# A change to a kernel

A Trainium2 kernel in raw Bass. Each change is traced through the code before it is run; then its result is given, and at the end why.

## The inputs

The reference program's inputs, by name, type and shape:

~~~text
x: float32 [16, 128, 256]
ctx_2048: float32 [16, 128, 256]
mask_BxS2_bk0: bool [16, 128]
L0_ffn_router_w: float32 [256, 16]
L0_ffn_router_b: float32 [16]
L0_ffn_expert_w: float32 [256, 256]
L0_ffn_expert_b: float32 [256]
L1_ffn_w_r: float32 [256]
L1_ffn_b_r: float32 []
L1_ffn_w1: float32 [256, 1024]
L1_ffn_b1: float32 [1024]
L1_ffn_w2: float32 [1024, 256]
L1_ffn_b2: float32 [256]
~~~

## The kernel

This version passes the check below. Parts that the changes do not touch are left out, as marked.

~~~python
from contextlib import ExitStack
import concourse.bass as bass
from concourse import mybir
F32 = mybir.dt.float32
BF16 = mybir.dt.bfloat16
I32 = mybir.dt.int32
U8 = mybir.dt.uint8
ALU = mybir.AluOpType
ACT = mybir.ActivationFunctionType
AX = mybir.AxisListType
P = 128
NB = 16
D = 256
NH = 8
C = P // NH
Q = 32
NU = NB // 2
STEPS = 2 * NH
NE = 16
KE = NB * P // NE
KT = P // 2
DF = 4 * D
NF = DF // P
NG = 4
EPS = 1e-5
MASKED = -1e30
SLOTS = 3
QROWS = 6 * C
SROWS = QROWS + 2
DIGITS = 15
DIGITS_A_TURN = 5
def build_program(nc, x, ctx_2048, mask, router_w, router_b, expert_w, expert_b,
                  w_r, b_r, w1, b1, w2, b2, out):
    with ExitStack() as stack:
        def sb(name, shape, dt=F32):
            return stack.enter_context(nc.sbuf_tensor(name, shape, dt))
        def bank(name):
            return stack.enter_context(nc.psum_tensor(name, [P, 512], F32))
        def sem(name):
            return stack.enter_context(nc.semaphore(name))
        q_parts_dram = nc.dram_tensor("q_parts_dram", (NU, 3, C, NH, 2 * D), BF16, kind="Internal").ap()
        k_parts_dram = nc.dram_tensor("k_parts_dram", (NU, 3, C, NH, 2 * D), BF16, kind="Internal").ap()
        xs = sb("xs", [P, NB, D])
        ctx = sb("ctx", [P, NB, D])
        ctx_stage = sb("ctx_stage", [P, 2, D])
# ... lines 46 to 59 left out
        qn = sb("qn", [P, 2, D])
        q_rest = sb("q_rest", [P, 2 * D])
        q_parts = sb("q_parts", [P, 3, 2 * D], BF16)
        k_rest = sb("k_rest", [P, 2 * D])
        k_parts = sb("k_parts", [P, 3, 2 * D], BF16)
        row_max = sb("row_max", [P, 2, 2, NH])
        neg_max = sb("neg_max", [NH, 2, 2, D], BF16)
        low = sb("low", [P, 1])
        high = sb("high", [P, 1])
# ... lines 69 to 106 left out
        trial = sb("trial", [P, 2, 3], I32)
        thr = sb("thr", [P, 1], I32)
        cand = sb("cand", [P, 3], I32)
        taken = sb("taken", [P, 1], I32)
# ... lines 111 to 121 left out
        mask_u8 = sb("mask_u8", [P, NB, P], U8)
        mask_bias = sb("mask_bias", [1, NB, P], BF16)
        valid = sb("valid", [P, NB])
# ... lines 125 to 156 left out
        score_bank = [bank("score_bank0"), bank("score_bank1")]
# ... lines 158 to 176 left out
        def is_first(u):
            return isinstance(u, int) and u == 0
        def is_n(u, n):
            return isinstance(u, int) and u == n
        def wait_apart(eng, semaphore, value):
            eng.wait_ge(semaphore, value)
            eng.sem_inc(s["passed"], 1)
        @block.sync
        def _(sp):
            x_rows = x.rearrange("b c n -> c b n")
            ctx_rows = ctx_2048.rearrange("b c n -> c b n")
            def load_stage(u):
                if not is_first(u):
                    sp.wait_ge(s["ctx_t"], u)
                    sp.wait_ge(s["k_split"], u)
                    sp.wait_ge(s["q_split"], u)
                sp.dma_start(ctx_stage[:, :, :], ctx_rows[:, bass.ds(2 * u, 2), :]).then_inc(s["staged"], 16)
                sp.dma_start(x_stage[:, :, :], x_rows[:, bass.ds(2 * u, 2), :]).then_inc(s["staged"], 16)
            def write_k_parts(u):
                sp.wait_ge(s["k_split"], u + 1)
                for part in range(3):
                    sp.dma_start(k_parts_dram[u, part].rearrange("d h n -> h d n"),
                                 k_parts[:, part, :]).then_inc(s["parts_written"], 16)
            def write_q_parts(u):
                sp.wait_ge(s["q_split"], u + 1)
                for part in range(3):
                    sp.dma_start(q_parts_dram[u, part].rearrange("d h n -> h d n"),
                                 q_parts[:, part, :]).then_inc(s["parts_written"], 16)
            def load_stacks(u, reused):
# ... lines 206 to 209 left out
                if reused:
                    wait_apart(sp, s["scorest_ready"], STEPS * (u - SLOTS + 1))
                k_rows = k_parts_dram[u].rearrange("p d h n -> (p d) (h n)")
                q_rows = q_parts_dram[u].rearrange("p d h n -> p d (h n)")
# ... lines 214 to 222 left out
            def load_neg_max(u, i):
                wait_apart(sp, s["neg_done"], 2 * u + i + 1)
                for part in range(2):
                    sp.dma_start(q_stack[QROWS + part:QROWS + part + 1, u % SLOTS, :, i, :],
                                 neg_max[:, i, part, :]).then_inc(neg_loaded[i], 16)
            def load_small():
                for half in range(2):
                    sp.dma_start(wr_moving[:, half, 0:D], expert_w[half * P:(half + 1) * P, :]).then_inc(s["w_small"], 16)
                    sp.dma_start(wr_moving[:, half, D:D + NE], router_w[half * P:(half + 1) * P, :]).then_inc(s["w_small"], 16)
                for dst, row in ((eb_rows[:, 0:D], expert_b), (eb_rows[:, D:D + NE], router_b),
                                 (wr_rows[:, :], w_r), (b2_rows[:, :], b2)):
                    sp.dma_start(dst, row.rearrange("(a n) -> a n", a=1).to_broadcast([P, row.shape[0]])).then_inc(s["w_small"], 16)
                sp.dma_start(br_rows[:, :], b_r.to_broadcast([P, 1])).then_inc(s["w_small"], 16)
                with nc.allow_non_contiguous_dma(reason="1024 single biases, one per partition and block"):
                    sp.dma_start(b1s[:, :], b1.rearrange("(k p) -> p k", p=P)).then_inc(s["w_big"], 16)
            load_stage(0)
            sp.dma_start(mask_u8[:, :, :], mask.rearrange("(a b) m -> a b m", a=1).to_broadcast([P, NB, P])).then_inc(s["mask_loaded"], 16)
            sp.wait_ge(s["ones_done"], 1)
            sp.dma_start(k_stack[QROWS:SROWS].rearrange("p s h b n -> p (s h) (b n)"),
# ... lines 242 to 253 left out
            def unit(u, more_stage, more_parts, more_max, reused):
                load_neg_max(u, 1)
                if more_parts:
                    write_k_parts(u + 2)
                    write_q_parts(u + 2)
                    if more_stage:
                        load_stage(u + 3)
                    load_stacks(u + 2, reused)
                if more_max:
                    load_neg_max(u + 1, 0)
# ... lines 264 to 269 left out
            unit(NU - 1, False, False, False, True)
            sp.wait_ge(s["scorest_ready"], STEPS * NU)
            sp.dma_start(w1s, w1.rearrange("(k p) f -> p k f", p=P)).then_inc(s["w_big"], 16)
            sp.dma_start(w2s, w2.rearrange("(k p) f -> p k f", p=P)).then_inc(s["w_big"], 16)
            def store(t):
                sp.wait_ge(s["f_out"], 2 * t + 2)
                sp.dma_start(out.rearrange("b t n -> t b n")[:, bass.ds(2 * t, 2), :],
                             out_rows[:, bass.ds(2 * t, 2), :]).then_inc(s["out_stored"], 16)
# ... lines 278 to 281 left out
        def _(pool):
# ... lines 283 to 286 left out
            def rest_k(u):
                wait_apart(pool, s["k_high"], u + 1)
                pool.tensor_tensor(k_rest[:, :], ctx_stage[:, :, :].rearrange("p b n -> p (b n)"), k_parts[:, 0, :],
                                   ALU.subtract).then_inc(s["k_rest"], 1)
            def low_k(u):
                wait_apart(pool, s["k_mid"], u + 1)
                pool.tensor_tensor(k_parts[:, 2, :], k_rest[:, :], k_parts[:, 1, :], ALU.subtract).then_inc(s["k_split"], 1)
            def rest_q(u):
                wait_apart(pool, s["q_high"], u + 1)
                pool.tensor_tensor(q_rest[:, :], qn[:, :, :].rearrange("p b n -> p (b n)"), q_parts[:, 0, :],
                                   ALU.subtract).then_inc(s["q_rest"], 1)
            def low_q(u):
                wait_apart(pool, s["q_mid"], u + 1)
                pool.tensor_tensor(q_parts[:, 2, :], q_rest[:, :], q_parts[:, 1, :], ALU.subtract).then_inc(s["q_split"], 1)
            def inverse_root(dst, variance, work, factor, known, summed, ready, n):
                wait_apart(pool, s[known], n + 1)
                pool.tensor_scalar(work, variance, EPS, factor, ALU.add, ALU.mult).then_inc(s[summed], 1)
                wait_apart(pool, s[summed], n + 1)
                pool.tensor_tensor(dst, work, minus_half[:, 0:dst.shape[1]], ALU.pow).then_inc(s[ready], 1)
            def root_q(u):
                inverse_root(rstd_q[:, :], mv0[:, :, 1], var16[:, :], float(C), "stats_q", "var_q", "root_q", u)
            def root_rows(b, i):
                inverse_root(rstd[:, i:i + 1], mv[:, i, 1:2], var_eps[:, i:i + 1], 1.0, "stats1", "var1", "root1", b)
            def keep_rows(rows, b, i):
                pool.tensor_copy(xs[:, b, :], rows[:, i, :]).then_inc(s["kept"], 1)
            def fill_values(b, u, i, first):
                if not first:
                    pool.wait_ge(s["pv_done"], NH * (b - 1))
                wait_apart(pool, s["vt_done"], u + 1)
                for odd in range(2):
                    from_ = vt[:, b, :, :].rearrange("p k (q o c) -> p k q o c", q=NH // 2, o=2)[:, :, :, odd, :]
                    ins = pool.tensor_copy(values_ones[:, i, :, :, odd, odd * C:odd * C + C], from_)
                ins.then_inc(s["values_ready"], 1)
# ... lines 320 to 323 left out
            root_q(2)
            def unit(u, first, parts, more_parts, last):
                if parts:
                    low_k(u + 2)
                    rest_q(u + 2)
                fill_values(2 * u + 1, u, 1, first)
                if parts:
                    low_q(u + 2)
                if not first:
                    root_rows(2 * u - 1, 1)
                    keep_rows(x_new, 2 * u - 1, 1)
                if not last:
                    fill_values(2 * u + 2, u + 1, 0, False)
                root_rows(2 * u, 0)
                keep_rows(x_new, 2 * u, 0)
                if more_parts:
                    rest_k(u + 3)
                    root_q(u + 3)
# ... lines 342 to 349 left out
            def c_roots(t):
                for i in range(2):
                    inverse_root(rstd[:, i:i + 1], mv[:, i, 1:2], var_eps[:, i:i + 1], 1.0,
                                 "c_stats", "c_var", "c_root", 2 * t + i)
# ... lines 354 to 374 left out
        def _(dve):
# ... lines 376 to 380 left out
            k = [0]
            def link(ins):
                k[0] += 1
                ins.then_inc(s["consts_done"], 1)
                dve.wait_ge(s["consts_done"], k[0])
            dve.tensor_copy(free_f[:, :], free_i[:, :])
            link(dve.tensor_copy(part_f[:, :], part_i[:, :]))
            dve.tensor_scalar(ident[:, :], free_f[:, :], part_f[:, 0:1], None, ALU.is_equal).then_inc(s["ident_done"], 1)
            dve.wait_ge(s["ident_done"], 1)
            def stats_q(u):
                if not is_first(u):
                    dve.wait_ge(s["q_split"], u)
                dve.wait_ge(s["staged"], 32 * (u + 1))
                for i in range(2):
                    dve.bn_stats(st[:, i, :], x_stage[:, i, :]).then_inc(s["bn_q"], 1)
                wait_apart(dve, s["bn_q"], 2 * u + 2)
                dve.bn_aggr(mv0[:, 0, :], st[:, 0, :])
                dve.bn_aggr(mv0[:, 1, :], st[:, 1, :]).then_inc(s["stats_q"], 1)
            stats_q(0)
            link(dve.tensor_scalar(earlier[:, :], free_f[:, :], part_f[:, 0:1], None, ALU.is_lt))
# ... lines 401 to 416 left out
            n_consts = k[0]
            def maximum(step, b, h, i, first_h):
                if first_h:
                    dve.wait_ge(s["max_t"], b - 1)
                dve.wait_ge(s["scores_ready"], step + 1)
                dve.tensor_reduce(row_max[:, i, :, h], score_bank[h % 2][:, :].rearrange("p (m n) -> p m n", m=2),
                                  AX.X, ALU.max).then_inc(s["max_done"], 1)
            def neg_low(b, i):
                dve.wait_ge(s["neg_hi"], b + 1)
                dve.scalar_tensor_tensor(neg_max[:, i, 1, :], t0_bank[0:NH, 0:D], -1.0, neg_max[:, i, 0, :],
                                         ALU.mult, ALU.subtract).then_inc(s["neg_done"], 1)
            def scale_q(u):
                dve.wait_ge(s["root_q"], u + 1)
                for i in range(2):
                    ins = dve.tensor_scalar(qn[:, i, :], x_stage[:, i, :], mv0[:, i, 0:1], rstd_q[:, i:i + 1],
                                            ALU.subtract, ALU.mult)
                ins.then_inc(s["q_ready"], 1)
            def gather_parts(b, i):
                odd_heads = pv_bank[i][:, D:2 * D]
                dve.wait_ge(s["even_taken"], b + 1)
                dve.scalar_tensor_tensor(denom[:, i, :], odd_heads, low[:, 0:1], sum_high[:, i, :],
                                         ALU.mult, ALU.add).then_inc(s["div_step"], 1)
                dve.scalar_tensor_tensor(numer[:, i, :], odd_heads, high[:, 0:1], num_low[:, i, :],
                                         ALU.mult, ALU.add).then_inc(s["div_step"], 1)
            def invert(b, i):
                dve.wait_ge(s["div_step"], 5 * b + 1)
                dve.reciprocal(denom_inv[:, i, :], denom[:, i, :]).then_inc(s["div_step"], 1)
            def bring_over(b, i):
                wait_apart(dve, s["div_step"], 5 * b + 3)
                dve.stream_shuffle(out=denom_own[:, i, :], in_=denom_inv[:, i, :],
                                   mask=[(n + C) % Q for n in range(Q)]).then_inc(s["div_step"], 1)
                dve.wait_ge(s["div_step"], 5 * b + 4)
                dve.tensor_tensor(numer[:, i, :], numer[:, i, :], denom_own[:, i, :], ALU.mult).then_inc(s["div_step"], 1)
            def add_x1(b, i, first):
                dve.wait_ge(s["div_step"], 5 * b + 5)
                if is_n(b, 0):
                    dve.wait_ge(s["x_loaded"], 16)
                if not first:
                    dve.wait_ge(s["kept"], b - 1)
                dve.tensor_tensor(x_new[:, i, :], numer[:, i, :], xs[:, b, :], ALU.add).then_inc(s["x1_done"], 1)
                dve.wait_ge(s["x1_done"], b + 1)
                dve.bn_stats(st3[:, i, :], x_new[:, i, :]).then_inc(s["bn1"], 1)
                wait_apart(dve, s["bn1"], b + 1)
                dve.bn_aggr(mv[:, i, :], st3[:, i, :]).then_inc(s["stats1"], 1)
            def scale_rows(b, i, first):
                if not first:
                    dve.wait_ge(s["xn_t"], b - 1)
                dve.wait_ge(s["root1"], b + 1)
                dve.tensor_scalar(xn[:, i, :], x_new[:, i, :], mv[:, i, 0:1], rstd[:, i:i + 1],
                                  ALU.subtract, ALU.mult).then_inc(s["xn_ready"], 1)
            def take_yw(b):
                dve.wait_ge(s["yw_ready"], b + 1)
                if is_n(b, 0):
                    dve.wait_ge(s["w_small"], 16 * 9)
                dve.tensor_tensor(y[:, b, :], t1_bank[:, 0:D], eb_rows[:, 0:D], ALU.add)
                dve.tensor_tensor(logits[:, b, :], t1_bank[:, D:D + NE], eb_rows[:, D:D + NE], ALU.add).then_inc(s["yw_done"], 1)
            def unit(u, first, second, last, parts, more_parts):
                a, b = 2 * u - 1, 2 * u
                for j in range(STEPS):
                    if not last:
                        maximum(STEPS * (u + 1) + j, 2 * (u + 1) + j // NH, j % NH, j // NH, j % NH == 0)
                    if j == 1 and parts:
                        scale_q(u + 2)
                    if j == 2:
                        neg_low(2 * u + 1, 1)
                    if j == 2 and not first:
                        gather_parts(a, 1)
                    if j == 3 and not first:
                        invert(a, 1)
                    if j == 4 and not first:
                        bring_over(a, 1)
                    if j == 5 and not first:
                        add_x1(a, 1, second)
                    if j == 6 and not first:
                        take_yw(2 * u - 2)
                    if j == 7 and not first:
                        scale_rows(a, 1, second)
                    if j == 10:
                        gather_parts(b, 0)
                    if j == 11 and not last:
                        neg_low(2 * u + 2, 0)
                    if j == 11:
                        invert(b, 0)
                    if j == 12:
                        bring_over(b, 0)
                    if j == 13:
                        add_x1(b, 0, first)
                    if j == 14 and not first:
                        take_yw(a)
                    if j == 15:
                        scale_rows(b, 0, first)
                    if j == 15 and more_parts:
                        stats_q(u + 3)
            def split_first(u):
                high, middle = k_parts[:, 0, :], k_parts[:, 1, :]
                dve.wait_ge(s["k_high"], u + 1)
                dve.tensor_tensor(k_rest[:, :], ctx_stage[:, :, :].rearrange("p b n -> p (b n)"), high,
                                  ALU.subtract).then_inc(s["k_rest"], 1)
                scale_q(u)
                dve.wait_ge(s["k_mid"], u + 1)
                dve.tensor_tensor(k_parts[:, 2, :], k_rest[:, :], middle, ALU.subtract).then_inc(s["k_split"], 1)
                high, middle = q_parts[:, 0, :], q_parts[:, 1, :]
                dve.wait_ge(s["q_high"], u + 1)
                dve.tensor_tensor(q_rest[:, :], qn[:, :, :].rearrange("p b n -> p (b n)"), high,
                                  ALU.subtract).then_inc(s["q_rest"], 1)
                dve.wait_ge(s["q_mid"], u + 1)
                dve.tensor_tensor(q_parts[:, 2, :], q_rest[:, :], middle, ALU.subtract).then_inc(s["q_split"], 1)
            split_first(0)
            dve.wait_ge(s["mask_loaded"], 16)
            dve.tensor_scalar(mask_bias[:, :, :], mask_u8[0:1, :, :], -1.0, -MASKED, ALU.add, ALU.mult)
            dve.tensor_reduce(valid[:, :], mask_u8[:, :, :], AX.X, ALU.max)
            stats_q(1)
            split_first(1)
            for j in range(2):
                maximum(j, 0, j, 0, False)
            with dve.Fori(1, NH // 2) as q:
                for j in range(2):
                    dve.wait_ge(s["scores_ready"], 2 * q + j + 1)
                    dve.tensor_reduce(row_max[:, 0, :, 2 * q + j],
                                      score_bank[j][:, :].rearrange("p (m n) -> p m n", m=2),
                                      AX.X, ALU.max).then_inc(s["max_done"], 1)
            neg_low(0, 0)
            with dve.Fori(0, NH // 2) as q:
                for j in range(2):
                    dve.wait_ge(s["scores_ready"], NH + 2 * q + j + 1)
                    dve.tensor_reduce(row_max[:, 1, :, 2 * q + j],
                                      score_bank[j][:, :].rearrange("p (m n) -> p m n", m=2),
                                      AX.X, ALU.max).then_inc(s["max_done"], 1)
            stats_q(2)
            unit(0, True, False, False, True, True)
            unit(1, False, True, False, True, True)
            with dve.Fori(2, NU - 3) as u:
                unit(u, False, False, False, True, True)
            unit(NU - 3, False, False, False, True, False)
            unit(NU - 2, False, False, False, False, False)
            unit(NU - 1, False, False, True, False, False)
            gather_parts(NB - 1, 1)
            invert(NB - 1, 1)
            bring_over(NB - 1, 1)
            add_x1(NB - 1, 1, False)
            take_yw(NB - 2)
            scale_rows(NB - 1, 1, False)
            take_yw(NB - 1)
            k[0] = n_consts
            dve.wait_ge(s["yw_done"], NB)
            link(dve.tensor_reduce(lg_max[:, :], logits[:, :, :], AX.X, ALU.max))
            dve.tensor_tensor(logits[:, :, :], logits[:, :, :], lg_max[:, :].unsqueeze(2).to_broadcast([P, NB, NE]),
                              ALU.subtract).then_inc(s["sh_exp"], 1)
            dve.wait_ge(s["sh_exp"], 2)
            link(dve.tensor_reduce(lg_sum[:, :], logits[:, :, :], AX.X, ALU.add))
            link(dve.reciprocal(lg_inv[:, :], lg_sum[:, :]))
            dve.tensor_tensor(logits[:, :, :], logits[:, :, :], lg_inv[:, :].unsqueeze(2).to_broadcast([P, NB, NE]),
                              ALU.mult).then_inc(s["sh_exp"], 1)
            link(dve.memset(thr[:, :], 0))
            dve.memset(trial[:, 0, :], 4 ** (DIGITS - 1))
            for n in range(3):
                dve.memset(cand[:, n:n + 1], (n + 1) * 4 ** (DIGITS - 1))
                ins = dve.memset(trial[:, 1, n:n + 1], (n + 1) * 4 ** (DIGITS - 2))
            link(ins)
            dve.wait_ge(s["st_t"], 1)
            link(dve.tensor_copy(st_probs[:, :, :], t0_bank[:, 0:2 * P].rearrange("p (g t) -> p g t", g=2)))
            marks = junk, above, equal
            with dve.Fori(0, DIGITS // DIGITS_A_TURN) as turn:
                for n in (turn * DIGITS_A_TURN + r for r in range(DIGITS_A_TURN)):
                    for m in range(3):
                        ins = dve.tensor_scalar(marks[m][:, :, :], st_probs[:, :, :], cand[:, m:m + 1].bitcast(F32), None,
                                                ALU.is_ge, ALU.add, accum_out=count[:, m:m + 1])
                    ins.then_inc(s["counted"], 1)
                    dve.wait_ge(s["totalled"], n + 1)
                    dve.scalar_tensor_tensor(reached[:, :], t1_bank[:, 0:3], float(KE), trial[:, 0, :],
                                             ALU.is_ge, ALU.mult, accum_out=digit[:, :]).then_inc(s["cand_ready"], 1)
                    dve.wait_ge(s["cand_ready"], 4 * n + 1)
                    dve.tensor_copy(taken[:, :], digit[:, :]).then_inc(s["cand_ready"], 1)
                    dve.wait_ge(s["cand_ready"], 4 * n + 2)
                    dve.scalar_tensor_tensor(cand[:, :], trial[:, 1, :], thr[:, 0:1], taken[:, 0:1].to_broadcast([P, 3]),
                                             ALU.bitwise_or, ALU.bitwise_or).then_inc(s["cand_ready"], 1)
                    dve.wait_ge(s["cand_ready"], 4 * n + 3)
                    dve.tensor_tensor(thr[:, :], thr[:, :], taken[:, :], ALU.bitwise_or)
                    dve.tensor_scalar(trial[:, :, :], trial[:, :, :], 2, None, ALU.logical_shift_right).then_inc(s["cand_ready"], 1)
            dve.wait_ge(s["cand_ready"], 4 * DIGITS)
            threshold = thr[:, :].bitcast(F32)
            dve.tensor_scalar(above[:, :, :], st_probs[:, :, :], threshold, None, ALU.is_gt, ALU.add,
                              accum_out=count[:, 0:1]).then_inc(s["counted"], 1)
            link(dve.tensor_scalar(equal[:, :, :], st_probs[:, :, :], threshold, None, ALU.is_equal))
            for g in range(2):
                link(dve.tensor_tensor_scan(running[:, g, :], ones[:, :], equal[:, g, :], 0.0, ALU.mult, ALU.add))
            dve.tensor_copy(totals[:, :], running[:, :, P - 1]).then_inc(s["eq_counted"], 1)
            dve.wait_ge(s["gt_total"], 1)
            dve.wait_ge(s["eq_total"], 1)
            link(dve.tensor_scalar(need[:, :], t1_bank[:, 3:4], -1.0, float(KE), ALU.mult, ALU.add))
            link(dve.tensor_copy(base[:, :], t1_bank[:, 4:6]))
            link(dve.tensor_tensor(base[:, 1:2], t1_bank[:, 6:7], base[:, 1:2], ALU.add))
            for g in range(2):
                link(dve.tensor_scalar(running[:, g, :], running[:, g, :], base[:, g:g + 1], need[:, 0:1], ALU.add, ALU.is_le))
            link(dve.tensor_tensor(equal[:, :, :], equal[:, :, :], running[:, :, :], ALU.mult))
            link(dve.tensor_tensor(above[:, :, :], above[:, :, :], equal[:, :, :], ALU.add))
            dve.tensor_tensor(gated[:, :, :], above[:, :, :], st_probs[:, :, :], ALU.mult).then_inc(s["gated_ready"], 1)
            dve.wait_ge(s["gate_t"], 1)
            link(dve.tensor_copy(gate[:, :], t0_bank[:, 0:NB]))
            def c_stats(b, i, first):
                if first:
                    dve.wait_ge(s["kept"], NB)
                else:
                    dve.wait_ge(s["c_x3"], b - 1)
                dve.scalar_tensor_tensor(x_new[:, i, :], y[:, b, :], gate[:, bass.ds(b, 1)], xs[:, b, :],
                                         ALU.mult, ALU.add).then_inc(s["c_bn"], 1)
                dve.wait_ge(s["c_bn"], 2 * b + 1)
                dve.bn_stats(st[:, i, :], x_new[:, i, :]).then_inc(s["c_bn"], 1)
                wait_apart(dve, s["c_bn"], 2 * b + 2)
                dve.bn_aggr(mv[:, i, :], st[:, i, :]).then_inc(s["c_stats"], 1)
            def c_scale(b, i, first):
                if not first:
                    dve.wait_ge(s["c_xn_t"], b - 1)
                dve.wait_ge(s["c_root"], b + 1)
                dve.tensor_scalar(xn[:, i, :], x_new[:, i, :], mv[:, i, 0:1], rstd[:, i:i + 1],
                                  ALU.subtract, ALU.mult).then_inc(s["c_xn"], 1)
            def d_scale(b, i, first):
                if not first:
                    dve.wait_ge(s["d_gath"], b - 1)
                dve.wait_ge(s["d_root"], b + 1)
                dve.tensor_scalar(z[:, i, :], x_new3[:, i, :], mv3[:, i, 0:1], rstd3[:, i:i + 1],
                                  ALU.subtract, ALU.mult).then_inc(s["d_z"], 1)
            def c_max(b, i):
                dve.wait_ge(s["c_scores"], b + 1)
                dve.tensor_reduce(sc_max[:, i:i + 1], c_bank[i][:, 256:384], AX.X, ALU.max).then_inc(s["c_max"], 1)
                dve.wait_ge(s["c_max"], b + 1)
                dve.tensor_scalar(sc_bias[:, i:i + 1], sc_max[:, i:i + 1], -(D ** -0.5), None,
                                  ALU.mult).then_inc(s["c_bias"], 1)
            def c_add(b, i, first):
                dve.wait_ge(s["c_exp"], b + 1)
                dve.reciprocal(sc_inv[:, i:i + 1], sc_sum[:, i:i + 1]).then_inc(s["c_coef"], 1)
                dve.wait_ge(s["c_coef"], 2 * b + 1)
                dve.tensor_tensor(sc_coef[:, i:i + 1], sc_inv[:, i:i + 1], valid[:, bass.ds(b, 1)],
                                  ALU.mult).then_inc(s["c_coef"], 1)
                dve.wait_ge(s["c_coef"], 2 * b + 2)
                dve.wait_ge(s["c_read"], b + 1)
                if not first:
                    dve.wait_ge(s["kept"], NB + b - 1)
                dve.scalar_tensor_tensor(x_new3[:, i, :], c_bank[i][:, 0:D], sc_coef[:, i:i + 1], x_new[:, i, :],
                                         ALU.mult, ALU.add).then_inc(s["c_x3"], 1)
            def d_stats(b, i):
                dve.wait_ge(s["c_x3"], b + 1)
                dve.bn_stats(st3[:, i, :], x_new3[:, i, :]).then_inc(s["d_bn"], 1)
                wait_apart(dve, s["d_bn"], b + 1)
                dve.bn_aggr(mv3[:, i, :], st3[:, i, :]).then_inc(s["d_stats"], 1)
            def d_score(b, i):
                dve.wait_ge(s["d_z"], b + 1)
                dve.tensor_tensor_reduce(out=z_work[:, i, :], in0=z[:, i, :], in1=wr_rows[:, :], scale=1.0, scalar=0.0,
                                         op0=ALU.mult, op1=ALU.add, accum_out=score0[:, i:i + 1]).then_inc(s["d_dot"], 1)
                dve.wait_ge(s["d_dot"], b + 1)
                dve.tensor_tensor(score[:, i:i + 1], score0[:, i:i + 1], br_rows[:, :], ALU.add).then_inc(s["d_score"], 1)
            def d_pick(b, i, first):
                row = d_bank[i][:, 0:P]
# ... lines 670 to 675 left out
                dve.wait_ge(s["d_rank"], 3 * b + 2)
                dve.tensor_tensor(rank[:, i:i + 1], rank_gt[:, i:i + 1], rank_eq[:, i:i + 1], ALU.add).then_inc(s["d_rank"], 1)
                dve.wait_ge(s["d_rank"], 3 * b + 3)
                if not first:
                    dve.wait_ge(s["d_gath"], b - 1)
                    dve.wait_ge(s["d_pickbf"], b - 1)
                dve.tensor_scalar(pick[:, i, :], free_f[:, 0:KT], rank[:, i:i + 1], None, ALU.is_equal).then_inc(s["d_pick"], 1)
            def f_take(t, first):
                if not first:
                    dve.wait_ge(s["f_sc"], 2 * t)
                dve.wait_ge(s["f_y"], t + 1)
                dve.tensor_tensor(taken_out[:, :], y_bank[:, 0:D], b2_rows[:, :], ALU.add).then_inc(s["f_taken"], 1)
            def f_add(b, i):
                dve.wait_ge(s["kept"], NB + b + 1)
                dve.wait_ge(s["f_sc"], b + 1)
                dve.tensor_tensor(out_rows[:, b, :], put_bank[i][:, 0:D], xs[:, b, :],
                                  ALU.add).then_inc(s["f_out"], 1)
            def turn(v, c, d, f, o, more_c):
                for i in range(2):
# ... lines 695 to 735 left out
        def _(act):
            def exponential(t, j, first):
                act.wait_ge(s["scorest_ready"], t + 1)
                if not first:
                    act.wait_ge(s["pv_done"], t - 3)
                act.activation(probs[:, j % 4, :], scoret_bank[j % 2][:, :], ACT.Exp).then_inc(s["exp_done"], 1)
            def neg_high(b, u, i):
                act.wait_ge(s["max_t"], b + 1)
                if not is_first(u):
                    act.wait_ge(neg_loaded[i], 32 * u)
                act.mul(neg_max[:, i, 0, :], t0_bank[0:NH, 0:D], -1.0).then_inc(s["neg_hi"], 1)
            def take_vt(u):
                act.wait_ge(s["ctx_t"], u + 1)
                act.copy(vt[:, bass.ds(2 * u, 2), :, :].rearrange("p b k c -> p (b k c)"),
                         t0_bank[:, :]).then_inc(s["vt_done"], 1)
            def high_k(u):
                if not is_first(u):
                    act.wait_ge(s["parts_written"], 96 * u)
                act.wait_ge(s["staged"], 32 * (u + 1))
                act.copy(k_parts[:, 0, :], ctx_stage[:, :, :].rearrange("p b n -> p (b n)")).then_inc(s["k_high"], 1)
            def mid_k(u):
                act.wait_ge(s["k_rest"], u + 1)
                act.copy(k_parts[:, 1, :], k_rest[:, :]).then_inc(s["k_mid"], 1)
            def high_q(u):
                act.wait_ge(s["q_ready"], u + 1)
                act.copy(q_parts[:, 0, :], qn[:, :, :].rearrange("p b n -> p (b n)")).then_inc(s["q_high"], 1)
            def mid_q(u):
                act.wait_ge(s["q_rest"], u + 1)
                act.copy(q_parts[:, 1, :], q_rest[:, :]).then_inc(s["q_mid"], 1)
            def take_even(b, i, first):
                act.wait_ge(s["pv_done"], NH * (b + 1))
                if not first:
                    act.wait_ge(s["div_step"], 5 * (b - 1))
                act.mul(sum_high[:, i, :], pv_bank[i][:, 0:D], high[:, 0:1])
                act.mul(num_low[:, i, :], pv_bank[i][:, 0:D], low[:, 0:1]).then_inc(s["even_taken"], 1)
            def take_xnt(b, i, first):
                act.wait_ge(s["xn_t"], b + 1)
                if not first:
                    act.wait_ge(s["yw_ready"], b - 1)
                act.copy(xnt[:, i].rearrange("p k t -> p (k t)"), t1_bank[:, 0:D]).then_inc(s["xnt_copied"], 1)
            high_k(0)
            mid_k(0)
            take_vt(0)
            high_q(0)
            mid_q(0)
            high_k(1)
            mid_k(1)
            take_vt(1)
            high_q(1)
            mid_q(1)
            neg_high(0, 0, 0)
            act.wait_ge(s["neg_done"], 1)
            for part in range(2):
                act.dma_start(q_stack[QROWS + part:QROWS + part + 1, 0, :, 0, :],
                              neg_max[:, 0, part, :]).then_inc(neg_loaded[0], 16)
            high_k(2)
            def unit(u, first, second, last, parts, more_parts):
                for j in range(STEPS):
                    exponential(STEPS * u + j, j, first and j < 4)
                    if j == 0 and parts:
                        mid_k(u + 2)
                    if j == 1:
                        neg_high(2 * u + 1, u, 1)
                    if j == 1 and not first:
                        take_even(2 * u - 1, 1, second)
                    if j == 2 and parts:
                        high_q(u + 2)
                    if j == 3 and not first:
                        take_xnt(2 * u - 2, 0, second)
                    if j == 4 and parts:
                        mid_q(u + 2)
                    if j == 6 and parts:
                        take_vt(u + 2)
                    if j == 9:
                        take_even(2 * u, 0, first)
                    if j == 10 and not last:
                        neg_high(2 * u + 2, u + 1, 0)
                    if j == 11 and not first:
                        take_xnt(2 * u - 1, 1, second)
                    if j == 13 and more_parts:
                        high_k(u + 3)
            unit(0, True, False, False, True, True)
            unit(1, False, True, False, True, True)
            with act.Fori(2, NU - 3) as u:
                unit(u, False, False, False, True, True)
            unit(NU - 3, False, False, False, True, False)
            unit(NU - 2, False, False, False, False, False)
            unit(NU - 1, False, False, True, False, False)
            take_even(NB - 1, 1, False)
            take_xnt(NB - 2, 0, False)
            take_xnt(NB - 1, 1, False)
            act.wait_ge(s["sh_exp"], 1)
            act.activation(logits[:, :, :], logits[:, :, :], ACT.Exp).then_inc(s["sh_exp"], 1)
            def turn(v, c, d, f):
                if c:
                    for i in range(2):
# ... lines 832 to 874 left out
        def _(pe):
            def scores(step, u, b_in, h, free):
                if free is not None:
                    pe.wait_ge(s["max_done"], free)
                slot = u % SLOTS
                for m in range(2):
                    ins = pe.matmul(score_bank[h % 2][:, m * D:(m + 1) * D],
                                    q_stack[0:QROWS, slot, h, b_in, m * P:(m + 1) * P],
                                    k_stack[0:QROWS, slot, h, b_in, :], start=True, stop=True)
                ins.then_inc(s["scores_ready"], 1)
            def scores_t(t, u, j, free):
                b_in, h = j // NH, j % NH
# ... lines 887 to 895 left out
                ins.then_inc(s["scorest_ready"], 1)
            def values(t, b, j, first):
                i, h = j // NH, j % NH
                if h == 0:
                    pe.wait_ge(s["values_ready"], b + 1)
                    if not first:
                        pe.wait_ge(s["div_step"], 5 * (b - 2) + 2)
                pe.wait_ge(s["exp_done"], t + 1)
                pair, odd = h // 2, h % 2
                for k in range(2):
                    ins = pe.matmul(pv_bank[i][pair * Q:(pair + 1) * Q, odd * D:(odd + 1) * D],
                                    values_ones[:, i, k, pair, odd, :], probs[:, j % 4, k * D:(k + 1) * D],
                                    start=(k == 0), stop=(k == 1))
                ins.then_inc(s["pv_done"], 1)
            def max_t(b, i):
                pe.wait_ge(s["max_done"], NH * (b + 1))
                for m in range(2):
                    ins = pe.transpose(t0_bank[0:NH, m * P:(m + 1) * P], row_max[:, i, m, :], ident[:, :])
                ins.then_inc(s["max_t"], 1)
            def ctx_t(u):
                pe.wait_ge(s["staged"], 32 * (u + 1))
                for i in range(2):
                    for k in range(2):
                        ins = pe.transpose(t0_bank[:, (2 * i + k) * P:(2 * i + k + 1) * P],
                                           ctx_stage[:, i, k * P:(k + 1) * P], ident[:, :])
                ins.then_inc(s["ctx_t"], 1)
            def xn_t(b, i):
                pe.wait_ge(s["xn_ready"], b + 1)
                for k in range(2):
                    ins = pe.transpose(t1_bank[:, k * P:(k + 1) * P], xn[:, i, k * P:(k + 1) * P], ident[:, :])
                ins.then_inc(s["xn_t"], 1)
            def yw(b, i):
                pe.wait_ge(s["xnt_copied"], b + 1)
                for k in range(2):
                    ins = pe.matmul(t1_bank[:, 0:D + NE], xnt[:, i, k, :], wr_moving[:, k, :],
                                    start=(k == 0), stop=(k == 1))
                ins.then_inc(s["yw_ready"], 1)
            pe.wait_ge(s["ident_done"], 1)
            pe.wait_ge(s["ones_done"], 1)
            ctx_t(0)
            pe.wait_ge(s["vt_done"], 1)
            ctx_t(1)
            pe.wait_ge(s["stacks_loaded"], 96)
            scores(0, 0, 0, 0, None)
            scores(1, 0, 0, 1, None)
            for step in range(2, STEPS):
                scores(step, 0, step // NH, step % NH, step - 1)
                if step == NH + 1:
                    pe.wait_ge(s["vt_done"], 2)
                    max_t(0, 0)
            pe.wait_ge(s["w_ones"], 16)
            scores_t(0, 0, 0, False)
            scores_t(1, 0, 1, False)
            def unit(u, first, second, last, parts):
                for j in range(STEPS):
                    if j < STEPS - 2:
                        scores_t(STEPS * u + j + 2, u, j + 2, True)
                    elif not last:
                        scores_t(STEPS * (u + 1) + j - 14, u + 1, j - 14, True)
                    if not last:
                        if j == 0:
                            pe.wait_ge(s["stacks_loaded"], 96 * (u + 2))
                        scores(STEPS * (u + 1) + j, u + 1, j // NH, j % NH, STEPS * (u + 1) + j - 1)
                    values(STEPS * u + j, 2 * u + j // NH, j, first)
                    if j == 0:
                        pe.wait_ge(s["neg_done"], 2 * u + 1)
                        max_t(2 * u + 1, 1)
                    if j == 1 and not first:
                        if not second:
                            pe.wait_ge(s["yw_done"], 2 * u - 2)
                        xn_t(2 * u - 2, 0)
                    if j == 5 and not first:
                        if second:
                            pe.wait_ge(s["w_small"], 16 * 9)
                        yw(2 * u - 2, 0)
                    if j == 4 and parts:
                        pe.wait_ge(s["neg_done"], 2 * u + 2)
                        ctx_t(u + 2)
                    if j == 9 and not last:
                        if parts:
                            pe.wait_ge(s["vt_done"], u + 3)
                        else:
                            pe.wait_ge(s["neg_done"], 2 * u + 2)
                        max_t(2 * u + 2, 0)
                    if j == 9 and not first:
                        pe.wait_ge(s["yw_done"], 2 * u - 1)
                        xn_t(2 * u - 1, 1)
                    if j == 12 and not first:
                        yw(2 * u - 1, 1)
            unit(0, True, False, False, True)
            unit(1, False, True, False, True)
            with pe.Fori(2, NU - 2) as u:
                unit(u, False, False, False, True)
            unit(NU - 2, False, False, False, False)
            unit(NU - 1, False, False, True, False)
            for i in range(2):
                b = NB - 2 + i
                pe.wait_ge(s["yw_done"], b)
                xn_t(b, i)
                yw(b, i)
            pe.wait_ge(s["sh_exp"], 3)
            for g in range(2):
                ins = pe.transpose(t0_bank[:, g * P:(g + 1) * P],
                                   logits[:, NH * g:NH * (g + 1), :].rearrange("p b e -> p (b e)"), ident[:, :])
            ins.then_inc(s["st_t"], 1)
            with pe.Fori(0, DIGITS // DIGITS_A_TURN) as turn:
                for n in (turn * DIGITS_A_TURN + r for r in range(DIGITS_A_TURN)):
                    pe.wait_ge(s["counted"], n + 1)
                    pe.matmul(t1_bank[:, 0:3], same_expert[:, :], count[:, :], start=True, stop=True).then_inc(s["totalled"], 1)
            pe.wait_ge(s["counted"], DIGITS + 1)
            pe.matmul(t1_bank[:, 3:4], same_expert[:, :], count[:, 0:1], start=True, stop=True).then_inc(s["gt_total"], 1)
            pe.wait_ge(s["eq_counted"], 1)
# ... lines 1008 to 1013 left out
            def hidden(t, h):
                for k in range(2):
                    ins = pe.matmul(hid_bank[h // 4][:, (h % 4) * P:(h % 4 + 1) * P], w1s[:, k, h * P:(h + 1) * P],
                                    zg[:, k, bass.ds(P * t, P)], start=(k == 0), stop=(k == 1))
                ins.then_inc(s["f_h"], 1)
# ... lines 1019 to 1102 left out
_INS = ['x', 'ctx_2048', 'mask_BxS2_bk0', 'L0_ffn_router_w', 'L0_ffn_router_b', 'L0_ffn_expert_w',
        'L0_ffn_expert_b', 'L1_ffn_w_r', 'L1_ffn_b_r', 'L1_ffn_w1', 'L1_ffn_b1', 'L1_ffn_w2', 'L1_ffn_b2']
_OUTS = [((16, 128, 256), 'float32')]
def kernel(**inputs):
# ... lines 1107 to 1112 left out
    for name in _INS:
# ... lines 1114 to 1117 left out
        args.append(nc.dram_tensor(f"in_{name}_dram", a.shape, _mybir.dt.from_np(a.dtype), kind="ExternalInput").ap())
    for i, (shape, dtype) in enumerate(_OUTS):
        dt = _mybir.dt.from_np(_np.dtype(dtype))
        args.append(nc.dram_tensor(f"out_{i}_dram", shape, dt, kind="ExternalOutput").ap())
# ... lines 1122 to 1125 left out
~~~

## The check

Each version is built for the chip and then run in the instruction-level simulator with its race detector on. The run must end, and the outputs must be finite and agree with the reference within bounds. A version can fail by a data race, a semaphore race, a deadlock, NaN or inf, wrong values, a read of memory that it has not written, or a refusal by the build. The simulator fills memory that was never written with NaN and refuses most reads of bytes that still belong to an earlier tile.

## Change 1, to the kernel above

~~~diff
--- before.py
+++ after.py
@@ -475,73 +475,38 @@
                 for j in range(STEPS):
                     if not last:
                         maximum(STEPS * (u + 1) + j, 2 * (u + 1) + j // NH, j % NH, j // NH, j % NH == 0)
+                    if j == 1:
+                        neg_low(2 * u + 1, 1)
+                    if j == 1 and not first:
+                        gather_parts(a, 1)
                     if j == 1 and parts:
                         scale_q(u + 2)
-                    if j == 2:
-                        neg_low(2 * u + 1, 1)
                     if j == 2 and not first:
-                        gather_parts(a, 1)
+                        invert(a, 1)
                     if j == 3 and not first:
-                        invert(a, 1)
+                        bring_over(a, 1)
                     if j == 4 and not first:
-                        bring_over(a, 1)
+                        add_x1(a, 1, second)
                     if j == 5 and not first:
-                        add_x1(a, 1, second)
+                        take_yw(2 * u - 2)
                     if j == 6 and not first:
-                        take_yw(2 * u - 2)
-                    if j == 7 and not first:
                         scale_rows(a, 1, second)
+                    if j == 9 and not last:
+                        neg_low(2 * u + 2, 0)
+                    if j == 9:
+                        gather_parts(b, 0)
                     if j == 10:
-                        gather_parts(b, 0)
-                    if j == 11 and not last:
-                        neg_low(2 * u + 2, 0)
+                        invert(b, 0)
                     if j == 11:
-                        invert(b, 0)
+                        bring_over(b, 0)
                     if j == 12:
-                        bring_over(b, 0)
-                    if j == 13:
                         add_x1(b, 0, first)
-                    if j == 14 and not first:
+                    if j == 13 and not first:
                         take_yw(a)
-                    if j == 15:
+                    if j == 14:
                         scale_rows(b, 0, first)
                     if j == 15 and more_parts:
                         stats_q(u + 3)
-            def split_first(u):
-                high, middle = k_parts[:, 0, :], k_parts[:, 1, :]
-                dve.wait_ge(s["k_high"], u + 1)
-                dve.tensor_tensor(k_rest[:, :], ctx_stage[:, :, :].rearrange("p b n -> p (b n)"), high,
-                                  ALU.subtract).then_inc(s["k_rest"], 1)
-                scale_q(u)
-                dve.wait_ge(s["k_mid"], u + 1)
-                dve.tensor_tensor(k_parts[:, 2, :], k_rest[:, :], middle, ALU.subtract).then_inc(s["k_split"], 1)
-                high, middle = q_parts[:, 0, :], q_parts[:, 1, :]
-                dve.wait_ge(s["q_high"], u + 1)
-                dve.tensor_tensor(q_rest[:, :], qn[:, :, :].rearrange("p b n -> p (b n)"), high,
-                                  ALU.subtract).then_inc(s["q_rest"], 1)
-                dve.wait_ge(s["q_mid"], u + 1)
-                dve.tensor_tensor(q_parts[:, 2, :], q_rest[:, :], middle, ALU.subtract).then_inc(s["q_split"], 1)
-            split_first(0)
-            dve.wait_ge(s["mask_loaded"], 16)
-            dve.tensor_scalar(mask_bias[:, :, :], mask_u8[0:1, :, :], -1.0, -MASKED, ALU.add, ALU.mult)
-            dve.tensor_reduce(valid[:, :], mask_u8[:, :, :], AX.X, ALU.max)
-            stats_q(1)
-            split_first(1)
-            for j in range(2):
-                maximum(j, 0, j, 0, False)
-            with dve.Fori(1, NH // 2) as q:
-                for j in range(2):
-                    dve.wait_ge(s["scores_ready"], 2 * q + j + 1)
-                    dve.tensor_reduce(row_max[:, 0, :, 2 * q + j],
-                                      score_bank[j][:, :].rearrange("p (m n) -> p m n", m=2),
-                                      AX.X, ALU.max).then_inc(s["max_done"], 1)
-            neg_low(0, 0)
-            with dve.Fori(0, NH // 2) as q:
-                for j in range(2):
-                    dve.wait_ge(s["scores_ready"], NH + 2 * q + j + 1)
-                    dve.tensor_reduce(row_max[:, 1, :, 2 * q + j],
-                                      score_bank[j][:, :].rearrange("p (m n) -> p m n", m=2),
-                                      AX.X, ALU.max).then_inc(s["max_done"], 1)
             stats_q(2)
             unit(0, True, False, False, True, True)
             unit(1, False, True, False, True, True)
@@ -567,33 +532,35 @@
             link(dve.reciprocal(lg_inv[:, :], lg_sum[:, :]))
             dve.tensor_tensor(logits[:, :, :], logits[:, :, :], lg_inv[:, :].unsqueeze(2).to_broadcast([P, NB, NE]),
                               ALU.mult).then_inc(s["sh_exp"], 1)
-            link(dve.memset(thr[:, :], 0))
-            dve.memset(trial[:, 0, :], 4 ** (DIGITS - 1))
+            dve.memset(thr[:, :], 0)
+            dve.memset(taken[:, :], 0)
+            dve.memset(trial[:, 0, :], 4 ** DIGITS)
             for n in range(3):
                 dve.memset(cand[:, n:n + 1], (n + 1) * 4 ** (DIGITS - 1))
-                ins = dve.memset(trial[:, 1, n:n + 1], (n + 1) * 4 ** (DIGITS - 2))
-            link(ins)
+                ins = dve.memset(trial[:, 1, n:n + 1], (n + 1) * 4 ** (DIGITS - 1))
+            ins.then_inc(s["cand_ready"], 1)
             dve.wait_ge(s["st_t"], 1)
             link(dve.tensor_copy(st_probs[:, :, :], t0_bank[:, 0:2 * P].rearrange("p (g t) -> p g t", g=2)))
             marks = junk, above, equal
             with dve.Fori(0, DIGITS // DIGITS_A_TURN) as turn:
                 for n in (turn * DIGITS_A_TURN + r for r in range(DIGITS_A_TURN)):
+                    dve.wait_ge(s["cand_ready"], 4 * n + 1)
                     for m in range(3):
                         ins = dve.tensor_scalar(marks[m][:, :, :], st_probs[:, :, :], cand[:, m:m + 1].bitcast(F32), None,
                                                 ALU.is_ge, ALU.add, accum_out=count[:, m:m + 1])
                     ins.then_inc(s["counted"], 1)
+                    dve.tensor_tensor(thr[:, :], thr[:, :], taken[:, :], ALU.bitwise_or)
+                    dve.tensor_scalar(trial[:, :, :], trial[:, :, :], 2, None, ALU.logical_shift_right).then_inc(s["cand_ready"], 1)
+                    dve.wait_ge(s["cand_ready"], 4 * n + 2)
                     dve.wait_ge(s["totalled"], n + 1)
                     dve.scalar_tensor_tensor(reached[:, :], t1_bank[:, 0:3], float(KE), trial[:, 0, :],
                                              ALU.is_ge, ALU.mult, accum_out=digit[:, :]).then_inc(s["cand_ready"], 1)
-                    dve.wait_ge(s["cand_ready"], 4 * n + 1)
+                    dve.wait_ge(s["cand_ready"], 4 * n + 3)
                     dve.tensor_copy(taken[:, :], digit[:, :]).then_inc(s["cand_ready"], 1)
-                    dve.wait_ge(s["cand_ready"], 4 * n + 2)
+                    dve.wait_ge(s["cand_ready"], 4 * n + 4)
                     dve.scalar_tensor_tensor(cand[:, :], trial[:, 1, :], thr[:, 0:1], taken[:, 0:1].to_broadcast([P, 3]),
                                              ALU.bitwise_or, ALU.bitwise_or).then_inc(s["cand_ready"], 1)
-                    dve.wait_ge(s["cand_ready"], 4 * n + 3)
-                    dve.tensor_tensor(thr[:, :], thr[:, :], taken[:, :], ALU.bitwise_or)
-                    dve.tensor_scalar(trial[:, :, :], trial[:, :, :], 2, None, ALU.logical_shift_right).then_inc(s["cand_ready"], 1)
-            dve.wait_ge(s["cand_ready"], 4 * DIGITS)
+            link(dve.tensor_tensor(thr[:, :], thr[:, :], taken[:, :], ALU.bitwise_or))
             threshold = thr[:, :].bitcast(F32)
             dve.tensor_scalar(above[:, :, :], st_probs[:, :, :], threshold, None, ALU.is_gt, ALU.add,
                               accum_out=count[:, 0:1]).then_inc(s["counted"], 1)
@@ -792,25 +759,25 @@
             def unit(u, first, second, last, parts, more_parts):
                 for j in range(STEPS):
                     exponential(STEPS * u + j, j, first and j < 4)
+                    if j == 0 and not first:
+                        take_even(2 * u - 1, 1, second)
                     if j == 0 and parts:
                         mid_k(u + 2)
-                    if j == 1:
+                    if j == 0:
                         neg_high(2 * u + 1, u, 1)
-                    if j == 1 and not first:
-                        take_even(2 * u - 1, 1, second)
+                    if j == 2 and not first:
+                        take_xnt(2 * u - 2, 0, second)
                     if j == 2 and parts:
                         high_q(u + 2)
-                    if j == 3 and not first:
-                        take_xnt(2 * u - 2, 0, second)
                     if j == 4 and parts:
                         mid_q(u + 2)
                     if j == 6 and parts:
                         take_vt(u + 2)
-                    if j == 9:
+                    if j == 8:
                         take_even(2 * u, 0, first)
-                    if j == 10 and not last:
+                    if j == 9 and not last:
                         neg_high(2 * u + 2, u + 1, 0)
-                    if j == 11 and not first:
+                    if j == 10 and not first:
                         take_xnt(2 * u - 1, 1, second)
                     if j == 13 and more_parts:
                         high_k(u + 3)
@@ -956,31 +923,31 @@
                         if j == 0:
                             pe.wait_ge(s["stacks_loaded"], 96 * (u + 2))
                         scores(STEPS * (u + 1) + j, u + 1, j // NH, j % NH, STEPS * (u + 1) + j - 1)
-                    values(STEPS * u + j, 2 * u + j // NH, j, first)
                     if j == 0:
                         pe.wait_ge(s["neg_done"], 2 * u + 1)
                         max_t(2 * u + 1, 1)
-                    if j == 1 and not first:
+                    if j == 8 and not last:
+                        if parts:
+                            pe.wait_ge(s["vt_done"], u + 3)
+                        else:
+                            pe.wait_ge(s["neg_done"], 2 * u + 2)
+                        max_t(2 * u + 2, 0)
+                    values(STEPS * u + j, 2 * u + j // NH, j, first)
+                    if j == 0 and not first:
                         if not second:
                             pe.wait_ge(s["yw_done"], 2 * u - 2)
                         xn_t(2 * u - 2, 0)
-                    if j == 5 and not first:
+                    if j == 4 and not first:
                         if second:
                             pe.wait_ge(s["w_small"], 16 * 9)
                         yw(2 * u - 2, 0)
                     if j == 4 and parts:
                         pe.wait_ge(s["neg_done"], 2 * u + 2)
                         ctx_t(u + 2)
-                    if j == 9 and not last:
-                        if parts:
-                            pe.wait_ge(s["vt_done"], u + 3)
-                        else:
-                            pe.wait_ge(s["neg_done"], 2 * u + 2)
-                        max_t(2 * u + 2, 0)
-                    if j == 9 and not first:
+                    if j == 8 and not first:
                         pe.wait_ge(s["yw_done"], 2 * u - 1)
                         xn_t(2 * u - 1, 1)
-                    if j == 12 and not first:
+                    if j == 11 and not first:
                         yw(2 * u - 1, 1)
             unit(0, True, False, False, True)
             unit(1, False, True, False, True)
~~~

### Trace

1. The diff, in its order.
 - DVE `unit`: `neg_low`, `gather_parts`, `invert`, `bring_over`, `add_x1`, `take_yw`, `scale_rows` move one slot earlier (two for `neg_low(2u+2, 0)`). Touches `neg_max`, `denom`, `numer`, `x_new`, `xn`, and semaphores `neg_hi`, `even_taken`, `div_step`, `x1_done`, `xn_ready`.
 - DVE prologue: deleted are the definition of `split_first`, `split_first(0)`, the `mask_loaded` wait, the writes of `mask_bias` and `valid`, `stats_q(1)`, `split_first(1)`, the maxima of steps 0 to 15, and `neg_low(0, 0)`. `stats_q(2)` stays. Touches `k_rest`, `k_parts`, `q_rest`, `q_parts`, `qn`, `row_max`, and `k_rest`, `k_split`, `q_ready`, `q_rest`, `q_split`, `stats_q`, `max_done`, `neg_done`.
 - DVE digit search: `thr`/`trial` updates move ahead of the `totalled` wait, `taken` is cleared, `trial` starts four times larger, `cand_ready` starts at 1.
 - ACT `unit`: `take_even`, `neg_high`, `take_xnt` move one slot earlier.
 - PE `unit`: `max_t` moves before `values`, at j = 0 and 8; `xn_t` and `yw` move one slot earlier.

2. DVE `unit`, u = 2. `gather_parts(3, 1)` at j = 1 waits `even_taken` >= 4. ACT supplies it with `take_even(3, 1, False)` at j = 0, which needs `pv_done` >= 32, the last `values` of unit 1. Is there a loop through this unit's PE work? No: `values` of unit 1 is before all of PE's unit 2. `neg_low(5, 1)` at j = 1 needs `neg_hi` >= 6, from `neg_high(5, 2, 1)` at ACT j = 0, which needs `max_t` >= 6. PE issues that at j = 0 after `max_done` >= 48, and steps 32 to 47 were reduced in DVE's unit 1. Closed.

3. Second half of u = 2. `gather_parts(4, 0)` at j = 9 needs `take_even(4, 0)` at ACT j = 8, hence `pv_done` >= 40, which PE reaches at its j = 7. `neg_low(6, 0)` at j = 9 needs `max_t` >= 7. PE's `max_t(6, 0)` at j = 8 needs `max_done` >= 56, reached by DVE's j = 7 maximum, and `vt_done` >= 5, given by ACT's `take_vt(4)` at j = 6 after PE's `ctx_t(4)` at j = 4. That `ctx_t` waits `neg_done` >= 6, met by DVE j = 1. No circle among the printed lines; `scores_t` is partly left out.

4. The `div_step` counts. Per block b there are two increments in `gather_parts`, one in `invert`, two in `bring_over`, and the order of blocks is unchanged: a = 2u-1 finishes by j = 3 and b = 2u starts at j = 9. So the waits 5b+1, 5b+3, 5b+4, 5b+5 still name the same instructions. Closed.

5. Digit search, counts. The last memset gives `cand_ready` = 1. At n = 0: wait 1, shift of `trial` gives 2, wait 2, `reached` gives 3, wait 3, `taken` gives 4, wait 4, `cand` gives 5, and n = 1 waits 4·1+1 = 5. At n = 14 the turn starts at 57 and ends at 61. The final OR reads `taken`, whose write was waited for at 60. Closed on synchronisation.

6. Digit search, values. `trial[:, 0, :]` starts at 4^15 = 2^30, which fits int32; after the first shift it is 4^14, the old first value. `trial[:, 1, n]` becomes (n+1)·4^13, the old value too. `thr` is ORed with the previous `taken` before the new one is found, and `cand` ORs `thr`, `taken` and `trial`, so each candidate equals the old one. At n = 14, row 0 is 4^15 >> 30 = 1. The OR after the loop adds the last digit. Closed.

7. Prologue of DVE. Was the deleted block placed elsewhere in the diff? The hunk goes from 73 lines to 38, a loss of 35, and the next hunk starts at 567 against 532, the same 35. None of the added lines holds `split_first`, a write to `mask_bias`, or the maxima. So it is gone entirely.

8. Who then increments what ACT waits for? ACT begins `high_k(0)`, which needs `staged` >= 32 from `load_stage(0)`; it runs and `k_high` = 1. Next is `mid_k(0)`: `act.wait_ge(s["k_rest"], u + 1)`, that is `k_rest` >= 1. The incrementers are the deleted DVE subtraction and Pool's `rest_k(u)`.

9. Can Pool supply it? Lines before `root_q(2)` are left out, but the diff leaves them alone. In the version before, DVE did units 0 and 1 itself, and `rest_k` for unit 2 needs `wait_apart(pool, s["k_high"], u + 1)`, so `k_high` >= 3. ACT gives the third `k_high` only at `high_k(2)`, after the `mid_k(0)` where it is stuck at `k_high` = 1. A Pool call for unit 0 would have doubled the passing version's increment and broken its `k_rest` counts. So ACT halts at `mid_k(0)`.

10. DVE itself. After `stats_q(0)` and the constants it now meets `stats_q(2)`, whose first line is `dve.wait_ge(s["q_split"], u)`, that is `q_split` >= 2. The two increments came from `split_first(0)` and `split_first(1)`. Pool's `low_q` first needs `q_mid` >= 3 for unit 2, which comes from ACT's `mid_q(2)`, far behind the stuck `mid_k(0)`. DVE halts with `q_split` = 0. This closes a circle independent of ACT's own halt: even `scale_q`, which raises `q_ready` for `high_q(0)`, is only reachable from DVE's `unit` after this wait.

11. The others. PE does `ctx_t(0)`, then waits `vt_done` >= 1 from ACT's `take_vt(0)`, which follows `mid_k(0)`; it halts. SP's `write_k_parts` waits `k_split` >= 1, never raised. Pool's `root_q` for unit 1 would need `stats_q` >= 2, also never raised. All five streams stop.

12. Could another fault be met sooner? `mask_bias` and `valid` are now never written, and any read of `mask_bias` would be of unwritten bytes. PE's reader, if in `scores_t`, comes after `stacks_loaded` >= 96, which needs the parts written by SP; `valid` is read in `c_add`, near the end. Neither is reached. What does run first, `stats_q(0)`, `high_k(0)`, the constants and `ctx_t(0)`, is ordered as before by `staged` and `ident_done`. No new operand appears there for the build to refuse.

13. Weighing. The reordering and the digit search's counts and values trace clean. The deleted prologue removes the sole increments of `k_rest`, `k_split`, `q_ready` and `q_split` for units 0 and 1, and ACT at `mid_k(0)` and DVE at `stats_q(2)` wait for them on every schedule. The unwritten mask buffers rank behind, since nothing reaches them. The forecast is a deadlock early in the run.

Verdict before the run: it deadlocks (chance of passing: 2 in 100).

### Result

The version deadlocked.

~~~text
DeadlockException: Deadlock detected!
simulate(): machine quiescent with 9 timeline(s) still parked — deadlock:
  Core 0: PL waits for DVE, DVE waits for PL.
  The program has branches, so an instruction said to be still to come may never run.
  Core 0: PL is stuck at I-393 (EventSemaphore, just before kernel.py:303): s_stats_q (Sem125) is 1 and must be >= 2. DVE I-831 (BNStatsAggregate, kernel.py:398) would add 1, but comes 5 instructions after I-825, where DVE is stuck; 3 more instructions would add to it.
  Core 0: DVE is stuck at I-825 (EventSemaphore, just before kernel.py:395): s_q_split (Sem124) is 0 and must be >= 2. PL I-423 (TensorTensor, kernel.py:300) would add 1, but comes 21 instructions after I-393, where PL is stuck; 2 more instructions would add to it.
  Core 0: ACT is stuck at I-2263 (TensorCopy, kernel.py:725): s_k_rest (Sem117) is 0 and must be >= 1. PL I-404 (TensorTensor, kernel.py:289) would add 1, but comes 8 instructions after I-393, where PL is stuck; 2 more instructions would add to it.
  Core 0: SP is stuck at I-58 (DMACopy, kernel.py:198): s_k_split (Sem119) is 0 and must be >= 1. PL I-413 (TensorTensor, kernel.py:293) would add 1, but comes 14 instructions after I-393, where PL is stuck; 2 more instructions would add to it.
  Core 0: PE is stuck at I-3042 (EventSemaphore, just before kernel.
~~~

## Trying a fix

Steps 7 to 11 found it: DVE is parked in `stats_q(2)` with `s_q_split` 0 of 2, PL on `s_stats_q` 1 of 2, ACT on `s_k_rest`, SP on `s_k_split`. PE's entry is cut. The deleted prologue must return before `stats_q(2)`, mask writes and maxima included.

~~~diff
--- before.py
+++ after.py
@@ -508,4 +508,39 @@
                     if j == 15 and more_parts:
                         stats_q(u + 3)
+            def split_first(u):
+                high, middle = k_parts[:, 0, :], k_parts[:, 1, :]
+                dve.wait_ge(s["k_high"], u + 1)
+                dve.tensor_tensor(k_rest[:, :], ctx_stage[:, :, :].rearrange("p b n -> p (b n)"), high,
+                                  ALU.subtract).then_inc(s["k_rest"], 1)
+                scale_q(u)
+                dve.wait_ge(s["k_mid"], u + 1)
+                dve.tensor_tensor(k_parts[:, 2, :], k_rest[:, :], middle, ALU.subtract).then_inc(s["k_split"], 1)
+                high, middle = q_parts[:, 0, :], q_parts[:, 1, :]
+                dve.wait_ge(s["q_high"], u + 1)
+                dve.tensor_tensor(q_rest[:, :], qn[:, :, :].rearrange("p b n -> p (b n)"), high,
+                                  ALU.subtract).then_inc(s["q_rest"], 1)
+                dve.wait_ge(s["q_mid"], u + 1)
+                dve.tensor_tensor(q_parts[:, 2, :], q_rest[:, :], middle, ALU.subtract).then_inc(s["q_split"], 1)
+            split_first(0)
+            dve.wait_ge(s["mask_loaded"], 16)
+            dve.tensor_scalar(mask_bias[:, :, :], mask_u8[0:1, :, :], -1.0, -MASKED, ALU.add, ALU.mult)
+            dve.tensor_reduce(valid[:, :], mask_u8[:, :, :], AX.X, ALU.max)
+            stats_q(1)
+            split_first(1)
+            for j in range(2):
+                maximum(j, 0, j, 0, False)
+            with dve.Fori(1, NH // 2) as q:
+                for j in range(2):
+                    dve.wait_ge(s["scores_ready"], 2 * q + j + 1)
+                    dve.tensor_reduce(row_max[:, 0, :, 2 * q + j],
+                                      score_bank[j][:, :].rearrange("p (m n) -> p m n", m=2),
+                                      AX.X, ALU.max).then_inc(s["max_done"], 1)
+            neg_low(0, 0)
+            with dve.Fori(0, NH // 2) as q:
+                for j in range(2):
+                    dve.wait_ge(s["scores_ready"], NH + 2 * q + j + 1)
+                    dve.tensor_reduce(row_max[:, 1, :, 2 * q + j],
+                                      score_bank[j][:, :].rearrange("p (m n) -> p m n", m=2),
+                                      AX.X, ALU.max).then_inc(s["max_done"], 1)
             stats_q(2)
             unit(0, True, False, False, True, True)
~~~

The restored block raises `k_split` and `q_split` to 2, `stats_q` to 2, `max_done` to 16 and `neg_done` to 1 before `stats_q(2)` and the units, and writes `mask_bias` and `valid`. The moved slots and the digit search's counts, 1 to 61, recount cleanly. The remaining risk is a fault in the reordered units or in the search that the early deadlock hid, since parts of `scores_t` and Pool are not printed. That risk looks small. Chance of passing: 89 in 100.

The patched version passed the check.

The pass confirms that the restored block, as one hunk, closes the fault; its parts were not tested alone, and nothing was run on a chip. It is a cure that gives up neither a moved slot nor the new digit search. The cause's "must return before `stats_q(2)`, mask writes and maxima included" is too strong: of the restored increments `stats_q(2)` itself waits for those of `q_split` and for the two of `bn_q` that `stats_q(1)` makes, and `valid` is read only in `c_add`.

## Why change 1 failed

The deciding rule is in the code and the message: a wait whose only remaining increments lie behind stuck instructions never ends. Before the change, both `split_first` calls and `stats_q(1)` stood ahead of `stats_q(2)` and made the increments that the printed waits of Pool, DVE, ACT and SP need. A chip would hang as well; the Trainium skill's page on debugging hangs lists unsatisfiable semaphore waits as a cause. That run was not made.

The trace in hindsight. Step 7 decided it and holds: 73 lines become 38, and the shift from 567 to 532 gives the same 35, which is the length of the restored block. Steps 8, 10 and 11 then name the waits that the message prints; the message makes Pool's wait for `stats_q` one half of the reported pair, while the trace reached the halt mainly through ACT. Steps 9 and 11 rested partly on left-out Pool lines, and the message settles both. Step 12's unwritten `mask_bias` and `valid` are gone from the patched version, whose restored lines write them. The closures in steps 2 to 6 agree with the pass of the patched version, which keeps those edits.

To carry over. When an edit drops lines, whatever else it moves, list every semaphore increment in them, find the waits on each engine that counted on it, and ask whether another increment can still reach each of them.
